# A change to a kernel

A Trainium2 kernel in raw Bass. Each change is traced through the code before it is run; then its result is given, and at the end why.

## The inputs

From the reference program:

~~~python
kernel_name = 'mk_dlrm_tower_d1_rec_r8_78c79f'
~~~

The reference program's inputs, by name, type and shape:

~~~text
dense_ctx: float32 [2048, 16]
ids: int32 [2048, 32]
tbl_0: float32 [1250, 64]
tbl_1: float32 [1250, 64]
tbl_2: float32 [125000, 64]
tbl_3: float32 [1250, 64]
tbl_4: float32 [1250, 64]
tbl_5: float32 [1250, 64]
tbl_6: float32 [1000, 64]
tbl_7: float32 [12500, 64]
tbl_8: float32 [1000, 64]
tbl_9: float32 [1000, 64]
tbl_10: float32 [1250, 64]
tbl_11: float32 [125000, 64]
tbl_12: float32 [125000, 64]
tbl_13: float32 [12500, 64]
tbl_14: float32 [12500, 64]
tbl_15: float32 [12500, 64]
tbl_16: float32 [12500, 64]
tbl_17: float32 [1000, 64]
tbl_18: float32 [1000, 64]
tbl_19: float32 [1250, 64]
tbl_20: float32 [1000, 64]
tbl_21: float32 [1250, 64]
tbl_22: float32 [1250, 64]
tbl_23: float32 [12500, 64]
tbl_24: float32 [1000, 64]
tbl_25: float32 [12500, 64]
tbl_26: float32 [1000, 64]
tbl_27: float32 [12500, 64]
tbl_28: float32 [1000, 64]
tbl_29: float32 [1000, 64]
tbl_30: float32 [1000, 64]
tbl_31: float32 [1000, 64]
W_top1: float32 [512, 512]
b_top1: float32 [512]
W_top2: float32 [512, 256]
b_top2: float32 [256]
W_top3: float32 [256, 1]
~~~

## The kernel

This version passes the check below. Parts that the changes do not touch are left out, as marked.

~~~python
from contextlib import ExitStack
import numpy as np
import concourse.bass as bass
from concourse import mybir
F32 = mybir.dt.float32
BF16 = mybir.dt.bfloat16
I32 = mybir.dt.int32
U32 = mybir.dt.uint32
ALU = mybir.AluOpType
ACT = mybir.ActivationFunctionType
AX = mybir.AxisListType
P = 128
BATCH = 2048
D = 64
TILES = BATCH // P
GROUPS = 4
GT = TILES // GROUPS
GB = GT * P
ROWS = [1250, 1250, 125000, 1250, 1250, 1250, 1000, 12500, 1000, 1000, 1250, 125000, 125000, 12500, 12500,
        12500, 12500, 1000, 1000, 1250, 1000, 1250, 1250, 12500, 1000, 12500, 1000, 12500, 1000, 1000, 1000, 1000]
FIELDS = len(ROWS)
SMALL = sorted((f for f in range(FIELDS) if ROWS[f] < 2000), key=lambda f: -ROWS[f])
MIDDLE = [f for f in range(FIELDS) if 2000 <= ROWS[f] < 20000]
LARGE = [f for f in range(FIELDS) if ROWS[f] >= 20000]
NSMALL, NBIG, NMID = len(SMALL), len(LARGE), len(MIDDLE)
NSTREAM = NSMALL + NMID
ORDER = SMALL + LARGE + MIDDLE
BIG0 = NSMALL
MID0 = NSMALL + NBIG
assert (NSMALL, NBIG, NMID) == (21, 3, 8)
HALF = P // 2
QA, QB = 20, 16
PACKS_A = -(-sum(ROWS[f] > HALF * QB for f in SMALL) // 2)
PACKS_B = -(-(NSMALL - 2 * PACKS_A) // 2)
PACKS = PACKS_A + PACKS_B
NA, NB = 2 * PACKS_A, NSMALL - 2 * PACKS_A
SROWS = PACKS_A * QA + PACKS_B * QB
CA_COLS = NA * QA
SCOLS = CA_COLS + NB * QB
SCOLS_PAD = 2 * SROWS
CHUNKS = 4
CROWS = SROWS // CHUNKS
QM = -(-12500 // P)
DH = D // 2
SLOT = QM * DH
NSLOT = 4
assert SROWS == 2 * QM and CROWS * D == SLOT and SLOT <= 2 * 2048
assert QA * HALF >= 1250 and QB * HALF >= 1000
Q = [QA] * NA + [QB] * NB + [QM] * NMID
FROWS = 3 * NSTREAM + 2
FPAD = 96
ONE = 3 * NSTREAM
assert FROWS <= FPAD
FEAT_BATCHES = [(0, GT), (GT, TILES - GT)]
FEAT_BANKS = [(0, 0, GT), (1, 0, GT), (0, GT, 6), (0, GT + 6, 6), (1, GT, 6), (1, GT + 6, 6)]
FEAT_NEEDS = [1, 2, 3, 3, 4, 4]
FEAT_BESIDE = {9: (2, 3), 12: (4, 5)}
DENSE = 16
H1, H2 = 512, 256
K1 = FIELDS * (FIELDS - 1) // 2 + DENSE
EARLY = K1 // 2
KE = EARLY // P
MT1, MT2 = H1 // P, H2 // P
MAGIC = 1.5 * 2.0 ** 23
def early_columns():
    c = [(i, 10 + j) for i in range(10) for j in range(10)]
    for a in (0, 10):
        c += [(a + i, a + 5 + j) for i in range(5) for j in range(5)]
    for d in range(1, 5):
        c += [(5 * b + i, 5 * b + i + d) for b in range(4) for i in range(5 - d)]
    c += [(i, 20) for i in range(20)]
    c += [(i, 21) for i in range(21)]
    return c + [(i, 22) for i in range(9)]
def late_columns():
    c = [(i, 22) for i in range(9, 22)] + [(i, 23) for i in range(23)]
    c += [(i, MID0 + m) for m in range(NMID - 1) for i in range(MID0)]
    c += [(24 + i, 27 + j) for i in range(3) for j in range(3)]
    for d in (1, 2):
        c += [(24 + 3 * b + i, 24 + 3 * b + i + d) for b in range(2) for i in range(3 - d)]
    c += [(i, 30) for i in range(24, 30)]
    return c + [(i, 31) for i in range(31)]
C_RECT, C_SQ, C_DIAG, C_20, C_21, C_22 = 16, 116, 166, 206, 226, 247
L_23, L_MID, L_RECT, L_DIAG, L_30, L_31 = 13, 36, 204, 213, 219, 225
assert len(early_columns()) + DENSE == EARLY and len(late_columns()) == K1 - EARLY
assert len(set(early_columns() + late_columns())) == K1 - DENSE
def pack_span(k):
    if k < PACKS_A:
        return 2 * QA * k, 2 * QA * (k + 1)
    a = CA_COLS + 2 * QB * (k - PACKS_A)
    return a, min(a + 2 * QB, SCOLS)
NI = PACKS + GT
SMALL_HOTS = GROUPS * NI
SMALL_PICKS = TILES
AHEAD = 36
def mid_hots(k):
    return SMALL_HOTS + 2 * GROUPS * k
def mid_picks(k):
    return SMALL_PICKS + GROUPS * k
def mid_hots_beside(g, m):
    return [(g, 2 * m), (g, 2 * m + 1)]
MID_PICKS = {(1, 3): 0, (2, 3): 1, (3, 3): 2}
PICKED_EARLY = len(MID_PICKS)
def l1_done(u):
    return MT1 * (u + 1) if u < GROUPS else MT1 * GROUPS + (MT1 + MT2) * (u - GROUPS) + MT1
def dlrm_tower(nc, dense, ids, qconst, hotc, maskc, small, mids, big, w1, b1, w2, b2, w3, out):
    ctx = ExitStack()
    with ctx:
        def sb(name, shape, dt):
            return ctx.enter_context(nc.sbuf_tensor(name, shape, dt))
        def ps(name, shape, dt=F32):
            return ctx.enter_context(nc.psum_tensor(name, shape, dt))
        def sem(name):
            return ctx.enter_context(nc.semaphore(name))
        slots = sb("slots", [P, NSLOT, SLOT], F32)
# ... lines 115 to 137 left out
        msums = sb("msums", [P, QM], F32)
        mparts = sb("mparts", [P, 2, 3, QM], BF16)
# ... lines 140 to 143 left out
        hots = [(area, area, lot, lot)[g][:, hot_at[g]:hot_at[g] + n_hot].bitcast(BF16).rearrange(
            "p (k b) -> p k b", k=PACKS) for g in range(GROUPS)]
        zE = area[:, 0:TILES * EARLY].rearrange("p (t k) -> p t k", t=TILES)
        zL = area[:, TILES * EARLY:TILES * EARLY + GT * EARLY].rearrange("p (t k) -> p t k", t=GT)
        rows = sb("rows", [P, NBIG, TILES, D], F32)
        hotm = sb("hotm", [P, 2, BATCH], BF16)
        masks = sb("masks", [P, 2, GT, SCOLS], BF16)
        maskm = sb("maskm", [P, 2, TILES, QM], BF16)
        prods = sb("prods", [P, TILES * QM], F32)
        prod = prods[:, 0:GT * SCOLS].rearrange("p (t c) -> p t c", t=GT)
        prodm = prods[:, :].rearrange("p (t q) -> p t q", t=TILES)
# ... lines 155 to 164 left out
        psL = ps("psL", [P, 2, 512])
# ... lines 166 to 171 left out
        d_dense = sem("d_dense")
        d_small = [sem(f"d_small{c}") for c in range(CHUNKS)]
        d_half = [sem(f"d_half{i}") for i in range(NSLOT)]
        d_sum = [sem(f"d_sum{i}") for i in range(NSLOT)]
        d_w1 = sem("d_w1")
        d_w2 = sem("d_w2")
        d_vec = sem("d_vec")
        d_big = [[sem(f"d_big{f}_{g}") for g in range(GROUPS)] for f in range(NBIG)]
# ... lines 180 to 186 left out
        dist_done = sem("dist_done")
        hot_done = sem("hot_done")
        small_summed = sem("small_summed")
        mid_summed = sem("mid_summed")
        parts_ready = sem("parts_ready")
        mparts_ready = sem("mparts_ready")
        picked = sem("picked")
        taken = sem("taken")
        zE_ready = sem("zE_ready")
        zL_body = sem("zL_body")
        zL_ready = sem("zL_ready")
# ... lines 198 to 205 left out
        y_copied = sem("y_copied")
        def z_bank(u, c):
            return psZ[:, 0, :] if u < GROUPS or c == 0 else psD[:, 0, :]
        block = ctx.enter_context(nc.Block())
        @block.sync
        def _(sp):
            sp.dma_start(ids_sb[:, :, :], ids).then_inc(d_ids, 16)
            sp.dma_start(q_sb[:, :, :], qconst).then_inc(d_q, 16)
            for c in range(CHUNKS):
                sp.dma_start(lot[:, c * SLOT:(c + 1) * SLOT],
                             small[:, c * SLOT:(c + 1) * SLOT]).then_inc(d_small[c], 16)
            for k in range(NMID):
                if k == NSLOT - 1:
                    sp.wait_ge(featT_done, len(FEAT_BANKS))
                if k >= NSLOT:
                    sp.wait_ge(mid_summed, k - NSLOT + 1)
                sp.dma_start(slots[:, k % NSLOT, :], mids[k][:, 0, :]).then_inc(d_half[k % NSLOT], 16)
                if k == 0:
                    sp.dma_start(dense_sb[:, :, :], dense).then_inc(d_dense, 16)
                    sp.dma_start(b1_sb[:, :], b1).then_inc(d_vec, 16)
                    sp.dma_start(b2_sb[:, :], b2).then_inc(d_vec, 16)
                    sp.dma_start(w3_sb[:, :], w3).then_inc(d_vec, 16)
                    sp.dma_start(w1_sb[:, :, :], w1).then_inc(d_w1, 16)
                if k == NSLOT:
                    sp.dma_start(w2_sb[:, :, :], w2).then_inc(d_w2, 16)
            sp.wait_ge(y_copied, 1)
            sp.dma_start(out, y_sb[:, :]).then_inc(d_out, 16)
            sp.wait_ge(d_out, 16)
        @block.gpsimd
        def _(pool):
            pool.memset(ident[:, :], 0.0).then_inc(ident_zero, 1)
            pool.memset(identb[:, :], 0.0).then_inc(ident_zero, 1)
            pool.wait_ge(ident_zero, 2)
            for m in (identb, ident):
                pool.affine_select(out=m[:, :], in_=m[:, :], compare_op=ALU.not_equal, fill=1.0, base=0,
                                   pattern=[[-1, P]], channel_multiplier=1).then_inc(ident_ready, 1)
            pool.wait_ge(d_ids, 16)
            def gather(f, t):
                pool.indirect_dma_start(
                    out=rows[:, f, t, :], out_offset=None, in_=big[f],
                    in_offset=bass.IndirectOffsetOnAxis(
                        ap=ids_sb[:, t, NSTREAM + f:NSTREAM + f + 1].bitcast(U32), axis=0),
                ).then_inc(d_big[f][t // GT], 16)
            def add_half_rows(k):
                i = k % NSLOT
                pool.wait_ge(d_half[i], 16 * (k // NSLOT + 1))
                pool.dma_start(slots[:, i, :], mids[k][:, 1, :], accum_op=ALU.add,
                               max_dma_last_dim=2 * SLOT).then_inc(d_sum[i], 16)
            for f in (0, 1):
                for t in range(TILES // 2):
                    gather(f, t)
            for t in range(TILES // 2, TILES // 2 + GT):
                gather(0, t)
            add_half_rows(0)
            add_half_rows(1)
            pool.wait_ge(picked, SMALL_PICKS)
            add_half_rows(2)
            for t in range(TILES // 2 + GT, TILES):
                gather(0, t)
            for t in range(TILES // 2, TILES):
                gather(1, t)
            add_half_rows(3)
            for t in range(TILES):
                gather(2, t)
                if t == 5:
                    add_half_rows(4)
                if t == 11:
                    add_half_rows(5)
            for k in range(6, NMID):
                add_half_rows(k)
        @block.scalar
        def _(act):
            n = 0
            act.dma_start(hotc_sb[:, :], hotc).then_inc(d_const, 16)
            act.dma_start(maskc_sb[:, :], maskc).then_inc(d_const, 16)
            def copy_feat(i):
                which, t0, nt = FEAT_BANKS[i]
                act.wait_ge(featT_done, i + 1)
                act.activation((featAT, featBT)[which][:, t0 * P:(t0 + nt) * P],
                               psH[0:FPAD, i % 2, :].bitcast(BF16)[:, 0:nt * P], ACT.Copy).then_inc(featT_copied, 1)
            def indicator(dst, cols, tiles=None):
                nonlocal n
                act.wait_ge(dist_done, n + 1)
                src = psD[:, n % 3, 0:cols]
                if tiles:
                    src = src.rearrange("p (t q) -> p t q", t=tiles)
                act.activation(dst, src, ACT.Relu, bias=1.0, scale=-1.0).then_inc(hot_done, 1)
                n += 1
            def small_hot(g, i):
                if g == 2 and i == 0:
                    act.wait_ge(small_summed, CHUNKS)
                if g >= 2 and i == PACKS:
                    act.wait_ge(taken, GT * (g - 1))
                if i < PACKS:
                    indicator(hots[g][:, i, :], GB)
                else:
                    indicator(masks[:, g % 2, i - PACKS, :], SCOLS)
            def mid_hot(k, i):
                if k >= 2 and i == 0:
                    act.wait_ge(taken, mid_picks(k - 1))
                if i < GROUPS:
                    indicator(hotm[:, k % 2, i * GB:(i + 1) * GB], GB)
                else:
                    indicator(maskm[:, k % 2, (i - GROUPS) * GT:(i - GROUPS + 1) * GT, :], GT * QM, GT)
            def copy_zT(u, c):
                if u >= 2:
                    act.wait_ge(h_done, l1_done(u - 2))
                act.wait_ge(zT_done, u * KE + c + 1)
                act.activation(zT[:, u % 2, c, :], z_bank(u, c), ACT.Copy).then_inc(zT_copied, 1)
            def early_part(u):
                for m in range(MT1):
                    for k, i in mid_hots_beside(u, m):
                        mid_hot(k, i)
                    act.wait_ge(h_done, MT1 * u + m + 1)
                    act.activation(h1part[:, u, m, :], psH[:, (MT1 * u + m) % 2, :], ACT.Identity,
                                   bias=b1_sb[:, m:m + 1]).then_inc(part_copied, 1)
                    if u + 1 < GROUPS and m >= MT1 - KE:
                        copy_zT(u + 1, m - (MT1 - KE))
# ... lines 324 to 333 left out
                copy_zT(0, c)
            for g in range(GROUPS):
                early_part(g)
            for k in range(GROUPS, NMID):
                for i in range(2 * GROUPS):
                    mid_hot(k, i)
            for c in range(KE):
# ... lines 341 to 358 left out
        def _(dve):
            v = nc.vector
            done = [0]
            def link(ins):
                done[0] += 1
                ins.then_inc(chain, 1)
                dve.wait_ge(chain, done[0])
            for ft in (featA, featB):
                v.memset(ft[:, :, ONE:FPAD], 1.0)
            link(v.memset(parts[:, :, :], 0.0))
            dve.wait_ge(d_ids, 16)
            dve.wait_ge(d_q, 16)
            def features(ft, t0, nt):
                x, x1, x2 = (ft[:, t0:t0 + nt, i * NSTREAM:(i + 1) * NSTREAM] for i in range(3))
                sq = tmp[2][:, t0:t0 + nt, :]
                link(v.tensor_tensor(sq, x, x, ALU.mult))
                link(v.tensor_copy(x1, sq))
                v.tensor_tensor(x2, sq, x1, ALU.subtract).then_inc(feat_ready, 1)
# ... lines 377 to 389 left out
            def halves(i, half):
                pp = slice(half * HALF, (half + 1) * HALF)
                na = 2 * QA * PACKS_A
                return (parts[pp, i, 0:na].rearrange("p (k h q) -> p k h q", h=2, q=QA)[:, :, half, :],
                        parts[pp, i, na:SCOLS_PAD].rearrange("p (k h q) -> p k h q", h=2, q=QB)[:, :, half, :])
            def small_rows(x, half):
                pp = slice(half * HALF, (half + 1) * HALF)
                na = QA * PACKS_A
                return (x[pp, 0:na].rearrange("p (k q) -> p k q", q=QA),
                        x[pp, na:SROWS].rearrange("p (k q) -> p k q", q=QB))
            def split_small():
                for i, src in ((0, sums), (1, rest)):
# ... lines 402 to 412 left out
                    else:
                        last.then_inc(parts_ready, 1)
            def small_take(g):
                dve.wait_ge(hot_done, NI * (g + 1))
                for t in range(GT):
                    n = g * GT + t
                    dve.wait_ge(picked, n + 1)
                    v.tensor_tensor(prod[:, t, :], psL[:, n % 2, 0:SCOLS], masks[:, g % 2, t, :],
                                    ALU.mult).then_inc(taken, 1)
                dve.wait_ge(taken, GT * (g + 1))
                tt = slice(g * GT, (g + 1) * GT)
                v.reduce_sum(s[:, tt, 0:NA], prod[:, :, 0:CA_COLS].rearrange("p t (f q) -> p t f q", q=QA),
                             axis=AX.X)
                link(v.reduce_sum(s[:, tt, NA:NSMALL],
                                  prod[:, :, CA_COLS:SCOLS].rearrange("p t (f q) -> p t f q", q=QB), axis=AX.X))
            def mid_sums(k):
                ms = msums[:, :]
                dve.wait_ge(d_sum[k % NSLOT], 16 * (k // NSLOT + 1))
                v.reduce_sum(ms, slots[:, k % NSLOT, :].rearrange("p (r d) -> p r d", d=DH),
                             axis=AX.X).then_inc(mid_summed, 1)
                dve.wait_ge(mid_summed, k + 1)
                if k >= 2:
                    dve.wait_ge(picked, mid_picks(k - 1))
                mrest = rest[:, 0:QM]
                link(v.tensor_copy(mparts[:, k % 2, 0, :], ms))
                link(v.tensor_tensor(mrest, ms, mparts[:, k % 2, 0, :], ALU.subtract))
                link(v.tensor_copy(mparts[:, k % 2, 1, :], mrest))
                v.tensor_tensor(mparts[:, k % 2, 2, :], mrest, mparts[:, k % 2, 1, :],
                                ALU.subtract).then_inc(mparts_ready, 1)
            def mid_product(k, g):
                n = mid_picks(k) + g
                tt = slice(g * GT, (g + 1) * GT)
                dve.wait_ge(picked, n + 1)
                v.tensor_tensor(prodm[:, tt, :], psL[:, n % 2, 0:GT * QM].rearrange("p (t q) -> p t q", t=GT),
                                maskm[:, k % 2, tt, :], ALU.mult).then_inc(taken, 1)
            def mid_take(k):
                dve.wait_ge(hot_done, mid_hots(k + 1))
                for g in range(GROUPS):
                    mid_product(k, g)
                dve.wait_ge(taken, mid_picks(k + 1))
                link(v.reduce_sum(s[:, :, MID0 + k:MID0 + k + 1], prodm, axis=AX.X))
            def last_take():
                k = NMID - 1
                dve.wait_ge(hot_done, mid_hots(k + 1))
                for g in range(GROUPS):
                    mid_product(k, g)
                    dve.wait_ge(taken, mid_picks(k) + g + 1)
                    tt = slice(g * GT, (g + 1) * GT)
                    link(v.reduce_sum(s[:, tt, FIELDS - 1:FIELDS], prodm[:, tt, :], axis=AX.X))
                    if g == 0:
                        late_last(0)
            def big_rows(f, g0, g1):
                for g in range(g0, g1):
                    dve.wait_ge(d_big[f][g], 16 * GT)
                tt = slice(g0 * GT, g1 * GT)
                link(v.reduce_sum(s[:, tt, BIG0 + f:BIG0 + f + 1], rows[:, f, tt, :], axis=AX.X))
            def outer(dst, tt, i0, ni, j0, nj):
                nt = tt.stop - tt.start
                return v.tensor_tensor(dst.rearrange("p t (i j) -> p t i j", j=nj),
                                       s[:, tt, i0:i0 + ni].unsqueeze(3).to_broadcast([P, nt, ni, nj]),
                                       s[:, tt, j0:j0 + nj].unsqueeze(2).to_broadcast([P, nt, ni, nj]), ALU.mult)
            def by_one(dst, tt, i0, ni, j):
                nt = tt.stop - tt.start
                return v.tensor_tensor(dst, s[:, tt, i0:i0 + ni],
                                       s[:, tt, j:j + 1].to_broadcast([P, nt, ni]), ALU.mult)
            def diagonal(dst, tt, i0, nb, b, d):
                x = s[:, tt, i0:i0 + nb * b].rearrange("p t (k i) -> p t k i", i=b)
                return v.tensor_tensor(dst.rearrange("p t (k i) -> p t k i", i=b - d),
                                       x[:, :, :, 0:b - d], x[:, :, :, d:b], ALU.mult)
            def early_small(tt):
                v.tensor_copy(zE[:, tt, 0:DENSE], dense_sb[:, tt, :])
                outer(zE[:, tt, C_RECT:C_SQ], tt, 0, 10, 10, 10)
                outer(zE[:, tt, C_SQ:C_SQ + 25], tt, 0, 5, 5, 5)
                outer(zE[:, tt, C_SQ + 25:C_DIAG], tt, 10, 5, 15, 5)
                c = C_DIAG
                for d in range(1, 5):
                    diagonal(zE[:, tt, c:c + 4 * (5 - d)], tt, 0, 4, 5, d)
                    c += 4 * (5 - d)
                by_one(zE[:, tt, C_20:C_21], tt, 0, 20, 20)
            def early_big(tt):
                by_one(zE[:, tt, C_21:C_22], tt, 0, 21, 21)
                by_one(zE[:, tt, C_22:EARLY], tt, 0, 9, 22).then_inc(zE_ready, 1)
            def late_body(g):
                tt = slice(g * GT, (g + 1) * GT)
                by_one(zL[:, :, 0:L_23], tt, 9, 13, 22)
                by_one(zL[:, :, L_23:L_MID], tt, 0, 23, 23)
                v.tensor_tensor(zL[:, :, L_MID:L_RECT].rearrange("p t (j i) -> p t j i", i=MID0),
                                s[:, tt, MID0:FIELDS - 1].unsqueeze(3).to_broadcast([P, GT, NMID - 1, MID0]),
                                s[:, tt, 0:MID0].unsqueeze(2).to_broadcast([P, GT, NMID - 1, MID0]), ALU.mult)
                outer(zL[:, :, L_RECT:L_DIAG], tt, 24, 3, 27, 3)
                diagonal(zL[:, :, L_DIAG:L_DIAG + 4], tt, 24, 2, 3, 1)
                diagonal(zL[:, :, L_DIAG + 4:L_30], tt, 24, 2, 3, 2)
                by_one(zL[:, :, L_30:L_31], tt, 24, 6, 30).then_inc(zL_body, 1)
            def late_last(g):
                tt = slice(g * GT, (g + 1) * GT)
                by_one(zL[:, :, L_31:EARLY], tt, 0, 31, 31).then_inc(zL_ready, 1)
            def late_z(g):
                dve.wait_ge(zT_done, KE * (GROUPS + g))
                late_body(g)
                late_last(g)
            def add_half(g, m):
                if g >= 2 and m == 0:
                    dve.wait_ge(h_done, l1_done(GROUPS + g - 2) + MT2)
                n = l1_done(GROUPS + g) - MT1 + m
                dve.wait_ge(h_done, n + 1)
                if g == 0 and m == 0:
                    dve.wait_ge(part_copied, MT1 * GROUPS)
                v.tensor_tensor(h1T[:, g % 2, m, :], psH[:, n % 2, :], h1part[:, g, m, :],
                                ALU.add).then_inc(h1_added, 1)
            first, second = slice(0, TILES // 2), slice(TILES // 2, TILES)
            for c in range(CHUNKS):
                dve.wait_ge(d_small[c], 16)
                rr = slice(c * CROWS, (c + 1) * CROWS)
                v.reduce_sum(sums[:, rr], small_sb[:, rr, :], axis=AX.X).then_inc(small_summed, 1)
            dve.wait_ge(small_summed, CHUNKS)
            split_small()
            small_take(0)
            small_take(1)
            dve.wait_ge(d_dense, 16)
            early_small(first)
            big_rows(0, 0, 2)
# ... lines 534 to 544 left out
            for k in range(2, NMID):
                mid_sums(k)
                mid_take(k - 1)
                if k == NMID - 2:
                    big_rows(2, 0, 4)
            late_body(0)
            last_take()
            for g in range(GROUPS):
                if 1 <= g < GROUPS - 2:
                    late_z(g + 1)
# ... lines 555 to 561 left out
        def _(pe):
            t_ = nc.tensor
            pe.wait_ge(ident_ready, 2)
            def feat_bank(i):
                which, t0, nt = FEAT_BANKS[i]
                pe.wait_ge(feat_ready, FEAT_NEEDS[i])
                if i >= 2:
                    pe.wait_ge(featT_copied, i - 1)
                o = psH[0:FPAD, i % 2, :].bitcast(BF16)
                for t in range(nt):
                    last = t_.transpose(o[:, t * P:(t + 1) * P], (featA, featB)[which][:, t0 + t, :], identb[:, :])
                last.then_inc(featT_done, 1)
            nd = 0
            def dist_bank():
                nonlocal nd
                if nd >= 3:
                    pe.wait_ge(hot_done, nd - 2)
                nd += 1
                return psD[:, (nd - 1) % 3, :]
            def small_dist(g, i):
                o = dist_bank()
                if i < PACKS:
                    t_.matmul(o, hotc_sb[:, i * P:(i + 1) * P], featAT[:, g * GB:(g + 1) * GB],
                              start=True, stop=True).then_inc(dist_done, 1)
                else:
                    c = (g * GT + i - PACKS) * P
                    t_.matmul(o[:, 0:SCOLS], featBT[:, c:c + P], maskc_sb[:, 0:SCOLS],
                              start=True, stop=True).then_inc(dist_done, 1)
            def mid_dist(k, i):
                o = dist_bank()
                if i < GROUPS:
                    t_.matmul(o, hotc_sb[:, (PACKS + k) * P:(PACKS + k + 1) * P],
                              featAT[:, i * GB:(i + 1) * GB], start=True, stop=True).then_inc(dist_done, 1)
                else:
                    for t in range(GT):
                        c = ((i - GROUPS) * GT + t) * P
                        last = t_.matmul(o[:, t * QM:(t + 1) * QM], featBT[:, c:c + P],
                                         maskc_sb[:, SCOLS + k * QM:SCOLS + (k + 1) * QM], start=True, stop=True)
                    last.then_inc(dist_done, 1)
            def small_pick(g, t):
                if t == 0:
                    pe.wait_ge(hot_done, NI * g + PACKS)
                n = g * GT + t
                if n >= 2:
                    pe.wait_ge(taken, n - 1)
                for k in range(PACKS):
                    c0, c1 = pack_span(k)
                    for i in range(3):
                        last = t_.matmul(psL[:, n % 2, c0:c1], hots[g][:, k, t * P:(t + 1) * P],
                                         parts[:, i, c0:c1], start=(i == 0), stop=(i == 2))
                last.then_inc(picked, 1)
            def mid_pick(k):
                pe.wait_ge(hot_done, mid_hots(k) + GROUPS)
                pe.wait_ge(mparts_ready, k + 1)
                for g in range(GROUPS):
                    n = mid_picks(k) + g
                    pe.wait_ge(taken, n - 1)
                    for t in range(GT):
                        c = (g * GT + t) * P
                        for i in range(3):
                            last = t_.matmul(psL[:, n % 2, t * QM:(t + 1) * QM], hotm[:, k % 2, c:c + P],
                                             mparts[:, k % 2, i, :], start=(i == 0), stop=(i == 2))
                    last.then_inc(picked, 1)
            def transposes(u, c):
                z = zE[:, u * GT:(u + 1) * GT, :] if u < GROUPS else zL
                if u < GROUPS and c == 0:
                    pe.wait_ge(zE_ready, u // 2 + 1)
                if u >= GROUPS:
                    pe.wait_ge(zL_body if c == 0 else zL_ready, u - GROUPS + 1)
                n = u * KE + c
                if u > GROUPS or (u == GROUPS and c == 0):
                    pe.wait_ge(zT_copied, n - 1 if u > GROUPS else n)
                elif u == GROUPS:
                    pe.wait_ge(hot_done, mid_hots(NMID))
                elif n >= 1:
                    pe.wait_ge(zT_copied, n)
                for t in range(GT):
                    last = t_.transpose(z_bank(u, c)[:, t * P:(t + 1) * P], z[:, t, c * P:(c + 1) * P], ident[:, :])
                last.then_inc(zT_done, 1)
            def h_bank_free(n):
                r = n - 2
                if r < 0:
                    return
                if r < MT1 * GROUPS:
                    pe.wait_ge(part_copied, r + 1)
                    return
                g, i = divmod(r - MT1 * GROUPS, MT1 + MT2)
                if i < MT1:
                    pe.wait_ge(h1_added, g * MT1 + i + 1)
                else:
                    pe.wait_ge(h2_ready, g * MT2 + i - MT1 + 1)
            def layer1(u, m):
                n = l1_done(u) - MT1 + m
                h_bank_free(n)
                k0 = 0 if u < GROUPS else KE
                for c in range(KE):
                    pe.wait_ge(zT_copied, u * KE + c + 1)
                    last = t_.matmul(psH[:, n % 2, :], w1_sb[:, k0 + c, m * P:(m + 1) * P], zT[:, u % 2, c, :],
                                     start=(c == 0), stop=(c == KE - 1))
                last.then_inc(h_done, 1)
            def layer2(g, m):
                n = l1_done(GROUPS + g) + m
                h_bank_free(n)
                for c in range(MT1):
                    pe.wait_ge(h1_ready, MT1 * g + c + 1)
                    last = t_.matmul(psH[:, n % 2, :], w2_sb[:, c, m * P:(m + 1) * P], h1T[:, g % 2, c, :],
                                     start=(c == 0), stop=(c == MT1 - 1))
                last.then_inc(h_done, 1)
            def layer3(g):
                if g == 0:
                    pe.wait_ge(taken, mid_picks(NMID))
                pe.wait_ge(h2_ready, MT2 * (g + 1))
                for t in range(GT):
                    for c in range(MT2):
                        last = t_.matmul(psY[:, g * GT + t:g * GT + t + 1], h2T[:, c, t * P:(t + 1) * P],
                                         w3_sb[:, c:c + 1], start=(c == 0), stop=(c == MT2 - 1))
                last.then_inc(y_done, 1)
            feat_bank(0)
            feat_bank(1)
            pe.wait_ge(d_const, 32)
            pe.wait_ge(featT_copied, 2)
            for i in range(NI):
                if i in FEAT_BESIDE:
                    for bank in FEAT_BESIDE[i]:
                        feat_bank(bank)
                small_dist(0, i)
            pe.wait_ge(featT_copied, len(FEAT_BANKS))
            for n_d in range(NI, AHEAD):
                small_dist(*divmod(n_d, NI))
            pe.wait_ge(parts_ready, 1)
            for n_p in range(2 * GT + 2):
                small_pick(*divmod(n_p, GT))
                for n_d in (AHEAD + 2 * n_p, AHEAD + 2 * n_p + 1):
                    small_dist(*divmod(n_d, NI))
            for n_d in range(AHEAD + 2 * (2 * GT + 2), SMALL_HOTS):
                small_dist(*divmod(n_d, NI))
            pe.wait_ge(d_w1, 16)
            for c in range(KE):
                transposes(0, c)
            for g in range(GROUPS):
                for m in range(MT1):
# ... lines 703 to 708 left out
                    if g == 0 and m == 2:
                        for t in range(GT):
                            small_pick(3, t)
                    if g + 1 < GROUPS and m >= MT1 - KE:
                        transposes(g + 1, m - (MT1 - KE))
                    if (g, m) in MID_PICKS:
                        mid_pick(MID_PICKS[g, m])
            for k in range(GROUPS, NMID):
                for i in range(2 * GROUPS):
                    mid_dist(k, i)
                    if i == GROUPS - 1:
                        mid_pick(k - 1)
            mid_pick(NMID - 1)
            pe.wait_ge(d_w2, 16)
            for c in range(KE):
                transposes(GROUPS, c)
# ... lines 725 to 765 left out
def kernel(**inputs):
# ... lines 767 to 769 left out
    from concourse.bass_utils import run_bass_kernel_spmd as _run
    def arr(name):
        return np.asarray(inputs[name])
    def padded(f, parts, q):
        t = arr(f"tbl_{f}")
        full = np.zeros((parts * q, D), t.dtype)
        full[:t.shape[0]] = t
        return full.reshape(parts, q * D)
# ... lines 778 to 785 left out
    rows = list(range(K1 - DENSE, K1))
    for i, j in early_columns() + late_columns():
        a, b = sorted((ORDER[i], ORDER[j]))
        rows.append(first[a] + b - a - 1)
    arrays = {
        "dense": arr("dense_ctx").reshape(P, TILES, DENSE),
        "ids": arr("ids")[:, SMALL + MIDDLE + LARGE].reshape(P, TILES, FIELDS),
        "qconst": qconst, "hotc": hotc, "maskc": maskc,
        "small": np.concatenate(small, axis=1),
    }
    for k in range(NMID):
        arrays[f"mid{k}"] = padded(MIDDLE[k], P, QM).reshape(P, QM, 2, DH).transpose(0, 2, 1, 3).reshape(P, 2, SLOT)
    for n, f in enumerate(LARGE):
        arrays[f"big{n}"] = arr(f"tbl_{f}")
    arrays["w1"] = arr("W_top1")[rows].reshape(K1 // P, P, H1).transpose(1, 0, 2)
    arrays["b1"] = arr("b_top1").reshape(MT1, P).T
    arrays["w2"] = arr("W_top2").reshape(MT1, P, H2).transpose(1, 0, 2)
    arrays["b2"] = arr("b_top2").reshape(MT2, P).T
    arrays["w3"] = arr("W_top3").reshape(MT2, P).T
    arrays = {k: np.ascontiguousarray(a) for k, a in arrays.items()}
    nc = _bacc.Bacc("TRN2", target_bir_lowering=False, num_devices=1)
    ap = {k: nc.dram_tensor(f"in_{k}", a.shape, _mybir.dt.from_np(a.dtype), kind="ExternalInput").ap()
          for k, a in arrays.items()}
    out = nc.dram_tensor("out_y", (P, TILES), _mybir.dt.float32, kind="ExternalOutput").ap()
# ... lines 810 to 815 left out
~~~

## The check

Each version is built for the chip and then run in the instruction-level simulator with its race detector on. The run must end, and the outputs must be finite and agree with the reference within bounds. A version can fail by a data race, a semaphore race, a deadlock, NaN or inf, wrong values, a read of memory that it has not written, or a refusal by the build. The simulator fills memory that was never written with NaN and refuses most reads of bytes that still belong to an earlier tile. The race detector takes semaphore waits and drains, with what follows from them, as order. Queue order serves between TensorE's matmuls and transposes, except in the row-tile case below; on another engine it does not order a compute instruction's write after an earlier compute instruction's read, whatever the distance. It also counts as data races, when nothing orders them, two engines on one PSUM bank and 32-partition quadrant, reads included; two matmuls from different row tiles of one tiling mode into one bank and quadrant; and two Pool instructions in which different Q7 cores both read or both write the same 16 partitions, the cores being counted from each operand's start partition. A wait on an engine's compute instruction covers its earlier compute instructions. Most reads of SBUF or PSUM bytes last written under another tensor's name are refused, padding included.

## Change 1, to the kernel above

~~~diff
--- before.py
+++ after.py
@@ -19,15 +19,19 @@
 ROWS = [1250, 1250, 125000, 1250, 1250, 1250, 1000, 12500, 1000, 1000, 1250, 125000, 125000, 12500, 12500,
         12500, 12500, 1000, 1000, 1250, 1000, 1250, 1250, 12500, 1000, 12500, 1000, 12500, 1000, 1000, 1000, 1000]
 FIELDS = len(ROWS)
+NMID = 5
+NFIRST = 2
 SMALL = sorted((f for f in range(FIELDS) if ROWS[f] < 2000), key=lambda f: -ROWS[f])
 MIDDLE = [f for f in range(FIELDS) if 2000 <= ROWS[f] < 20000]
 LARGE = [f for f in range(FIELDS) if ROWS[f] >= 20000]
-NSMALL, NBIG, NMID = len(SMALL), len(LARGE), len(MIDDLE)
+GATHERED = LARGE + MIDDLE[NMID:]
+NSMALL, NBIG = len(SMALL), len(GATHERED)
 NSTREAM = NSMALL + NMID
-ORDER = SMALL + LARGE + MIDDLE
+ORDER = SMALL + GATHERED[:NFIRST] + MIDDLE[:NMID] + GATHERED[NFIRST:]
 BIG0 = NSMALL
-MID0 = NSMALL + NBIG
-assert (NSMALL, NBIG, NMID) == (21, 3, 8)
+MID0 = NSMALL + NFIRST
+LAST0 = MID0 + NMID
+assert (NSMALL, NBIG, NMID, LAST0) == (21, 6, 5, 28)
 HALF = P // 2
 QA, QB = 20, 16
 PACKS_A = -(-sum(ROWS[f] > HALF * QB for f in SMALL) // 2)
@@ -41,10 +45,10 @@
 CHUNKS = 4
 CROWS = SROWS // CHUNKS
 QM = -(-12500 // P)
-DH = D // 2
-SLOT = QM * DH
+QH = QM // 2
+SLOT = QH * D
 NSLOT = 4
-assert SROWS == 2 * QM and CROWS * D == SLOT and SLOT <= 2 * 2048
+assert SROWS == 2 * QM and CROWS == QH and QM % 2 == 0
 assert QA * HALF >= 1250 and QB * HALF >= 1000
 Q = [QA] * NA + [QB] * NB + [QM] * NMID
 FROWS = 3 * NSTREAM + 2
@@ -72,15 +76,13 @@
     c += [(i, 21) for i in range(21)]
     return c + [(i, 22) for i in range(9)]
 def late_columns():
-    c = [(i, 22) for i in range(9, 22)] + [(i, 23) for i in range(23)]
-    c += [(i, MID0 + m) for m in range(NMID - 1) for i in range(MID0)]
-    c += [(24 + i, 27 + j) for i in range(3) for j in range(3)]
-    for d in (1, 2):
-        c += [(24 + 3 * b + i, 24 + 3 * b + i + d) for b in range(2) for i in range(3 - d)]
-    c += [(i, 30) for i in range(24, 30)]
-    return c + [(i, 31) for i in range(31)]
+    c = [(i, 22) for i in range(9, 22)]
+    c += [(i, MID0 + m) for m in range(NMID) for i in range(MID0)]
+    c += [(MID0 + i, MID0 + i + d) for d in range(1, NMID) for i in range(NMID - d)]
+    c += [(i, j) for j in range(LAST0, FIELDS) for i in range(LAST0)]
+    return c + [(LAST0 + i, LAST0 + i + d) for d in range(1, 4) for i in range(4 - d)]
 C_RECT, C_SQ, C_DIAG, C_20, C_21, C_22 = 16, 116, 166, 206, 226, 247
-L_23, L_MID, L_RECT, L_DIAG, L_30, L_31 = 13, 36, 204, 213, 219, 225
+L_MID, L_DIAG, L_LAST, L_TRI = 13, 128, 138, 250
 assert len(early_columns()) + DENSE == EARLY and len(late_columns()) == K1 - EARLY
 assert len(set(early_columns() + late_columns())) == K1 - DENSE
 def pack_span(k):
@@ -98,8 +100,8 @@
     return SMALL_PICKS + GROUPS * k
 def mid_hots_beside(g, m):
     return [(g, 2 * m), (g, 2 * m + 1)]
-MID_PICKS = {(1, 3): 0, (2, 3): 1, (3, 3): 2}
-PICKED_EARLY = len(MID_PICKS)
+MID_PICKS = {(1, 3): [(0, 0)], (2, 0): [(0, 1)], (2, 1): [(0, 2)], (2, 2): [(0, 3)],
+             (3, 0): [(1, 0)], (3, 1): [(1, 1)], (3, 2): [(1, 2)], (3, 3): [(1, 3)]}
 def l1_done(u):
     return MT1 * (u + 1) if u < GROUPS else MT1 * GROUPS + (MT1 + MT2) * (u - GROUPS) + MT1
 def dlrm_tower(nc, dense, ids, qconst, hotc, maskc, small, mids, big, w1, b1, w2, b2, w3, out):
@@ -145,7 +147,11 @@
             "p (k b) -> p k b", k=PACKS) for g in range(GROUPS)]
         zE = area[:, 0:TILES * EARLY].rearrange("p (t k) -> p t k", t=TILES)
         zL = area[:, TILES * EARLY:TILES * EARLY + GT * EARLY].rearrange("p (t k) -> p t k", t=GT)
-        rows = sb("rows", [P, NBIG, TILES, D], F32)
+        rows_first = sb("rows_first", [P, NFIRST, TILES, D], F32)
+        n_last = (NBIG - NFIRST) * GT * D
+        rows_early = sb("rows_early", [P, 2 * n_last], F32)
+        rows_last = [(rows_early, slots[:, 2, :])[g // 2][:, g % 2 * n_last:(g % 2 + 1) * n_last].rearrange(
+            "p (f t d) -> p f t d", f=NBIG - NFIRST, t=GT) for g in range(GROUPS)]
         hotm = sb("hotm", [P, 2, BATCH], BF16)
         masks = sb("masks", [P, 2, GT, SCOLS], BF16)
         maskm = sb("maskm", [P, 2, TILES, QM], BF16)
@@ -172,7 +178,6 @@
         d_dense = sem("d_dense")
         d_small = [sem(f"d_small{c}") for c in range(CHUNKS)]
         d_half = [sem(f"d_half{i}") for i in range(NSLOT)]
-        d_sum = [sem(f"d_sum{i}") for i in range(NSLOT)]
         d_w1 = sem("d_w1")
         d_w2 = sem("d_w2")
         d_vec = sem("d_vec")
@@ -187,7 +192,7 @@
         dist_done = sem("dist_done")
         hot_done = sem("hot_done")
         small_summed = sem("small_summed")
-        mid_summed = sem("mid_summed")
+        half_summed = sem("half_summed")
         parts_ready = sem("parts_ready")
         mparts_ready = sem("mparts_ready")
         picked = sem("picked")
@@ -206,6 +211,9 @@
         y_copied = sem("y_copied")
         def z_bank(u, c):
             return psZ[:, 0, :] if u < GROUPS or c == 0 else psD[:, 0, :]
+        def half_rows(h):
+            return (msums[:, QH * (h % 2):QH * (h % 2 + 1)],
+                    slots[:, h % NSLOT, :].rearrange("p (r d) -> p r d", d=D))
         block = ctx.enter_context(nc.Block())
         @block.sync
         def _(sp):
@@ -214,19 +222,19 @@
             for c in range(CHUNKS):
                 sp.dma_start(lot[:, c * SLOT:(c + 1) * SLOT],
                              small[:, c * SLOT:(c + 1) * SLOT]).then_inc(d_small[c], 16)
-            for k in range(NMID):
-                if k == NSLOT - 1:
+            for h in range(2 * NMID):
+                if h == NSLOT - 1:
                     sp.wait_ge(featT_done, len(FEAT_BANKS))
-                if k >= NSLOT:
-                    sp.wait_ge(mid_summed, k - NSLOT + 1)
-                sp.dma_start(slots[:, k % NSLOT, :], mids[k][:, 0, :]).then_inc(d_half[k % NSLOT], 16)
-                if k == 0:
+                if h >= NSLOT:
+                    sp.wait_ge(half_summed, h - NSLOT + 1)
+                sp.dma_start(slots[:, h % NSLOT, :], mids[h // 2][:, h % 2, :]).then_inc(d_half[h % NSLOT], 16)
+                if h == 1:
                     sp.dma_start(dense_sb[:, :, :], dense).then_inc(d_dense, 16)
                     sp.dma_start(b1_sb[:, :], b1).then_inc(d_vec, 16)
                     sp.dma_start(b2_sb[:, :], b2).then_inc(d_vec, 16)
                     sp.dma_start(w3_sb[:, :], w3).then_inc(d_vec, 16)
                     sp.dma_start(w1_sb[:, :, :], w1).then_inc(d_w1, 16)
-                if k == NSLOT:
+                if h == 2 * NMID - 1:
                     sp.dma_start(w2_sb[:, :, :], w2).then_inc(d_w2, 16)
             sp.wait_ge(y_copied, 1)
             sp.dma_start(out, y_sb[:, :]).then_inc(d_out, 16)
@@ -242,37 +250,26 @@
             pool.wait_ge(d_ids, 16)
             def gather(f, t):
                 pool.indirect_dma_start(
-                    out=rows[:, f, t, :], out_offset=None, in_=big[f],
+                    out=rows_first[:, f, t, :] if f < NFIRST else rows_last[t // GT][:, f - NFIRST, t % GT, :],
+                    out_offset=None, in_=big[f],
                     in_offset=bass.IndirectOffsetOnAxis(
                         ap=ids_sb[:, t, NSTREAM + f:NSTREAM + f + 1].bitcast(U32), axis=0),
                 ).then_inc(d_big[f][t // GT], 16)
-            def add_half_rows(k):
-                i = k % NSLOT
-                pool.wait_ge(d_half[i], 16 * (k // NSLOT + 1))
-                pool.dma_start(slots[:, i, :], mids[k][:, 1, :], accum_op=ALU.add,
-                               max_dma_last_dim=2 * SLOT).then_inc(d_sum[i], 16)
             for f in (0, 1):
                 for t in range(TILES // 2):
                     gather(f, t)
             for t in range(TILES // 2, TILES // 2 + GT):
                 gather(0, t)
-            add_half_rows(0)
-            add_half_rows(1)
-            pool.wait_ge(picked, SMALL_PICKS)
-            add_half_rows(2)
             for t in range(TILES // 2 + GT, TILES):
                 gather(0, t)
             for t in range(TILES // 2, TILES):
                 gather(1, t)
-            add_half_rows(3)
-            for t in range(TILES):
-                gather(2, t)
-                if t == 5:
-                    add_half_rows(4)
-                if t == 11:
-                    add_half_rows(5)
-            for k in range(6, NMID):
-                add_half_rows(k)
+            for g in range(GROUPS):
+                if g == 2:
+                    pool.wait_ge(half_summed, 2 * NMID - 3)
+                for f in range(NFIRST, NBIG):
+                    for t in range(g * GT, (g + 1) * GT):
+                        gather(f, t)
         @block.scalar
         def _(act):
             n = 0
@@ -427,10 +424,11 @@
                                   prod[:, :, CA_COLS:SCOLS].rearrange("p t (f q) -> p t f q", q=QB), axis=AX.X))
             def mid_sums(k):
                 ms = msums[:, :]
-                dve.wait_ge(d_sum[k % NSLOT], 16 * (k // NSLOT + 1))
-                v.reduce_sum(ms, slots[:, k % NSLOT, :].rearrange("p (r d) -> p r d", d=DH),
-                             axis=AX.X).then_inc(mid_summed, 1)
-                dve.wait_ge(mid_summed, k + 1)
+                for h in (2 * k, 2 * k + 1):
+                    dve.wait_ge(d_half[h % NSLOT], 16 * (h // NSLOT + 1))
+                    dst, src = half_rows(h)
+                    v.reduce_sum(dst, src, axis=AX.X).then_inc(half_summed, 1)
+                dve.wait_ge(half_summed, 2 * k + 2)
                 if k >= 2:
                     dve.wait_ge(picked, mid_picks(k - 1))
                 mrest = rest[:, 0:QM]
@@ -451,21 +449,11 @@
                     mid_product(k, g)
                 dve.wait_ge(taken, mid_picks(k + 1))
                 link(v.reduce_sum(s[:, :, MID0 + k:MID0 + k + 1], prodm, axis=AX.X))
-            def last_take():
-                k = NMID - 1
-                dve.wait_ge(hot_done, mid_hots(k + 1))
-                for g in range(GROUPS):
-                    mid_product(k, g)
-                    dve.wait_ge(taken, mid_picks(k) + g + 1)
-                    tt = slice(g * GT, (g + 1) * GT)
-                    link(v.reduce_sum(s[:, tt, FIELDS - 1:FIELDS], prodm[:, tt, :], axis=AX.X))
-                    if g == 0:
-                        late_last(0)
             def big_rows(f, g0, g1):
                 for g in range(g0, g1):
                     dve.wait_ge(d_big[f][g], 16 * GT)
                 tt = slice(g0 * GT, g1 * GT)
-                link(v.reduce_sum(s[:, tt, BIG0 + f:BIG0 + f + 1], rows[:, f, tt, :], axis=AX.X))
+                link(v.reduce_sum(s[:, tt, BIG0 + f:BIG0 + f + 1], rows_first[:, f, tt, :], axis=AX.X))
             def outer(dst, tt, i0, ni, j0, nj):
                 nt = tt.stop - tt.start
                 return v.tensor_tensor(dst.rearrange("p t (i j) -> p t i j", j=nj),
@@ -492,20 +480,31 @@
             def early_big(tt):
                 by_one(zE[:, tt, C_21:C_22], tt, 0, 21, 21)
                 by_one(zE[:, tt, C_22:EARLY], tt, 0, 9, 22).then_inc(zE_ready, 1)
+            def tall(dst, tt, i1, j0, nj):
+                nt = tt.stop - tt.start
+                return v.tensor_tensor(dst.rearrange("p t (j i) -> p t j i", i=i1),
+                                       s[:, tt, j0:j0 + nj].unsqueeze(3).to_broadcast([P, nt, nj, i1]),
+                                       s[:, tt, 0:i1].unsqueeze(2).to_broadcast([P, nt, nj, i1]), ALU.mult)
             def late_body(g):
                 tt = slice(g * GT, (g + 1) * GT)
-                by_one(zL[:, :, 0:L_23], tt, 9, 13, 22)
-                by_one(zL[:, :, L_23:L_MID], tt, 0, 23, 23)
-                v.tensor_tensor(zL[:, :, L_MID:L_RECT].rearrange("p t (j i) -> p t j i", i=MID0),
-                                s[:, tt, MID0:FIELDS - 1].unsqueeze(3).to_broadcast([P, GT, NMID - 1, MID0]),
-                                s[:, tt, 0:MID0].unsqueeze(2).to_broadcast([P, GT, NMID - 1, MID0]), ALU.mult)
-                outer(zL[:, :, L_RECT:L_DIAG], tt, 24, 3, 27, 3)
-                diagonal(zL[:, :, L_DIAG:L_DIAG + 4], tt, 24, 2, 3, 1)
-                diagonal(zL[:, :, L_DIAG + 4:L_30], tt, 24, 2, 3, 2)
-                by_one(zL[:, :, L_30:L_31], tt, 24, 6, 30).then_inc(zL_body, 1)
+                by_one(zL[:, :, 0:L_MID], tt, 9, 13, 22)
+                tall(zL[:, :, L_MID:L_DIAG], tt, MID0, MID0, NMID).then_inc(zL_body, 1)
+                c = L_DIAG
+                for d in range(1, NMID):
+                    diagonal(zL[:, :, c:c + NMID - d], tt, MID0, 1, NMID, d)
+                    c += NMID - d
             def late_last(g):
                 tt = slice(g * GT, (g + 1) * GT)
-                by_one(zL[:, :, L_31:EARLY], tt, 0, 31, 31).then_inc(zL_ready, 1)
+                for f in range(NFIRST, NBIG):
+                    dve.wait_ge(d_big[f][g], 16 * GT)
+                link(v.reduce_sum(s[:, tt, LAST0:FIELDS].rearrange("p t f -> p f t"), rows_last[g],
+                                  axis=AX.X))
+                tall(zL[:, :, L_LAST:L_TRI], tt, LAST0, LAST0, 4)
+                c = L_TRI
+                for d in range(1, 4):
+                    last = diagonal(zL[:, :, c:c + 4 - d], tt, LAST0, 1, 4, d)
+                    c += 4 - d
+                last.then_inc(zL_ready, 1)
             def late_z(g):
                 dve.wait_ge(zT_done, KE * (GROUPS + g))
                 late_body(g)
@@ -545,10 +544,9 @@
             for k in range(2, NMID):
                 mid_sums(k)
                 mid_take(k - 1)
-                if k == NMID - 2:
-                    big_rows(2, 0, 4)
+            mid_take(NMID - 1)
             late_body(0)
-            last_take()
+            late_last(0)
             for g in range(GROUPS):
                 if 1 <= g < GROUPS - 2:
                     late_z(g + 1)
@@ -610,18 +608,18 @@
                         last = t_.matmul(psL[:, n % 2, c0:c1], hots[g][:, k, t * P:(t + 1) * P],
                                          parts[:, i, c0:c1], start=(i == 0), stop=(i == 2))
                 last.then_inc(picked, 1)
-            def mid_pick(k):
-                pe.wait_ge(hot_done, mid_hots(k) + GROUPS)
-                pe.wait_ge(mparts_ready, k + 1)
-                for g in range(GROUPS):
-                    n = mid_picks(k) + g
-                    pe.wait_ge(taken, n - 1)
-                    for t in range(GT):
-                        c = (g * GT + t) * P
-                        for i in range(3):
-                            last = t_.matmul(psL[:, n % 2, t * QM:(t + 1) * QM], hotm[:, k % 2, c:c + P],
-                                             mparts[:, k % 2, i, :], start=(i == 0), stop=(i == 2))
-                    last.then_inc(picked, 1)
+            def mid_pick(k, g):
+                if g == 0:
+                    pe.wait_ge(hot_done, mid_hots(k) + GROUPS)
+                    pe.wait_ge(mparts_ready, k + 1)
+                n = mid_picks(k) + g
+                pe.wait_ge(taken, n - 1)
+                for t in range(GT):
+                    c = (g * GT + t) * P
+                    for i in range(3):
+                        last = t_.matmul(psL[:, n % 2, t * QM:(t + 1) * QM], hotm[:, k % 2, c:c + P],
+                                         mparts[:, k % 2, i, :], start=(i == 0), stop=(i == 2))
+                last.then_inc(picked, 1)
             def transposes(u, c):
                 z = zE[:, u * GT:(u + 1) * GT, :] if u < GROUPS else zL
                 if u < GROUPS and c == 0:
@@ -711,14 +709,15 @@
                             small_pick(3, t)
                     if g + 1 < GROUPS and m >= MT1 - KE:
                         transposes(g + 1, m - (MT1 - KE))
-                    if (g, m) in MID_PICKS:
-                        mid_pick(MID_PICKS[g, m])
-            for k in range(GROUPS, NMID):
-                for i in range(2 * GROUPS):
-                    mid_dist(k, i)
-                    if i == GROUPS - 1:
-                        mid_pick(k - 1)
-            mid_pick(NMID - 1)
+                    for k, b in MID_PICKS.get((g, m), []):
+                        mid_pick(k, b)
+            for b in range(GROUPS):
+                mid_pick(2, b)
+            for i in range(2 * GROUPS):
+                mid_dist(NMID - 1, i)
+            for k in range(3, NMID):
+                for b in range(GROUPS):
+                    mid_pick(k, b)
             pe.wait_ge(d_w2, 16)
             for c in range(KE):
                 transposes(GROUPS, c)
@@ -789,13 +788,13 @@
         rows.append(first[a] + b - a - 1)
     arrays = {
         "dense": arr("dense_ctx").reshape(P, TILES, DENSE),
-        "ids": arr("ids")[:, SMALL + MIDDLE + LARGE].reshape(P, TILES, FIELDS),
+        "ids": arr("ids")[:, SMALL + MIDDLE[:NMID] + GATHERED].reshape(P, TILES, FIELDS),
         "qconst": qconst, "hotc": hotc, "maskc": maskc,
         "small": np.concatenate(small, axis=1),
     }
     for k in range(NMID):
-        arrays[f"mid{k}"] = padded(MIDDLE[k], P, QM).reshape(P, QM, 2, DH).transpose(0, 2, 1, 3).reshape(P, 2, SLOT)
-    for n, f in enumerate(LARGE):
+        arrays[f"mid{k}"] = padded(MIDDLE[k], P, QM).reshape(P, 2, SLOT)
+    for n, f in enumerate(GATHERED):
         arrays[f"big{n}"] = arr(f"tbl_{f}")
     arrays["w1"] = arr("W_top1")[rows].reshape(K1 // P, P, H1).transpose(1, 0, 2)
     arrays["b1"] = arr("b_top1").reshape(MT1, P).T
~~~

### Trace

1. The hunks, in order.
- Constants: NMID 8→5, NFIRST=2, GATHERED of six tables, new ORDER, MID0=23, LAST0=28.
- Slots: QH=49, SLOT=49·64=3136 (98·32=3136 before).
- late_columns and the L_ offsets are rewritten.
- MID_PICKS now spreads single (k, g) picks; PICKED_EARLY goes.
- Buffers: rows becomes rows_first, rows_early, and rows_last over rows_early and slots[:, 2, :].
- Semaphores: d_sum goes; mid_summed becomes half_summed; d_big grows to 6×4.
- SP loads ten half tables; Pool loses its accumulating DMAs and gathers six tables.
- Vector: mid_sums, late_body and late_last change; last_take goes.
- PE: mid_pick(k, g), its call sites and the closing loop.
- Host: ids order, mid layout, gathered tables.

2. Columns. late_columns has 13 + 5·23 = 128, then 4+3+2+1 = 138, then 4·28 = 250, then 3+2+1 = 256. These equal L_MID.. L_TRI and EARLY = 256. `tall` puts j outside and i inside, as the list does. s holds 0..20 small, 21..22 first gathered, 23..27 middle, 28..31 last, which is ORDER. ids are SMALL+5+6 = 32 columns, and `NSTREAM + f` reaches 26..31. Indices agree. The host constants in `lookup_constants` are left out and not judged.

3. Half tables. h runs 0..9. h=0: slot 0, no wait. h=4: slot 0 again, behind `half_summed, 1`. h=9: slot 1, behind half_summed 6, which mid_sums(2) gives. Vector waits `d_half[h % NSLOT], 16 * (h // NSLOT + 1)`, so 16, 32, and 48 for h=8. Each slot has one load in flight, because the reload waits for the sum of the earlier one. Closed. msums is overwritten only after `link` has waited for its readers.

4. Does slot 2 get gathered into while a half table is in it? Slot 2 carries h=2 and h=6 only; h=10 does not exist. Pool waits `half_summed, 2 * NMID - 3` = 7, the increment of h=6's reduce. 2·1024 = 2048 elements fit in 3136. late_last waits 64 on each of d_big[2..5][g]. That wait closes both the reuse and the read.

5. zL. zL_body fires after columns 0..127 are written; transposes with c=0 read 0..127. The rest, 128..255, is read behind zL_ready, whose instruction comes last in late_last. The read of s[28:32] follows `link(v.reduce_sum(...))`. Ordered.

6. Does the spread of mid picks still fit the waits on ScalarE? The printed ACT line, which the diff leaves alone, is `if k >= 2 and i == 0: act.wait_ge(taken, mid_picks(k - 1))`. For k=2 that is mid_picks(1) = 16 + 4 = 20. early_part(2), m=0 calls `mid_hots_beside(2, 0)` = (2,0), (2,1) first, so this wait stands in front of the activation that copies psH for (2,0) and raises part_copied to 9.

7. Who brings taken to 20? Small products give 16. The products of k=0 are n=16..19, each behind `dve.wait_ge(picked, n + 1)`. So taken=20 needs picked=20, the pick (0,3). MID_PICKS now places it at `(2, 2): [(0, 3)]`; before, the whole of table 0 was picked at (1,3), ahead of all of u=2.

8. What does PE pass before that pick? Its loop body for (g, m) has lines 703 to 708 left out. layer1's calls for u < GROUPS are not printed elsewhere in the loop, so they should lie in those lines, ahead of the pick. The trips:
- (1,3): layer1 n=7; pick (0,0), n=16, waits taken 15.
- (2,0): n=8 needs part_copied 7, from early_part(1). Pick (0,1), n=17, waits taken 16.
- (2,1): n=9 needs part_copied 8, the last of early_part(1). Pick (0,2), n=18, waits taken 17, available from mid_take(0).
- (2,2): n=10, r=8, so `pe.wait_ge(part_copied, r + 1)` is 9. That copy is the one ACT holds behind taken 20 in step 6.

ACT waits for taken 20; Vector waits for picked 20 to make it; PE waits for part_copied 9 before issuing that pick. The three form a cycle: taken stops at 19 at most.

9. Could the left-out lines break the cycle? The distance banks tie the same knot: the psD bank cycle makes the k=2 distances, numbered from nd=76, wait `hot_done, nd - 2`. The fourth of them, nd=79, needs hot_done 77, which is mid_hot(2,0), the blocked instruction. If the distances run beside their indicators, as `mid_hots_beside` indicates, PE stops even at (2,1), with pick (0,2) not yet issued. Escaping would require layer1(2,2) to sit after the pick, yet no printed line there calls it. ACT's wait itself is fully printed, and no other instruction increments taken.

10. Does the same hold for k=3? mid_hot(3,0) waits taken 24 at early_part(3), m=0, while picks (1,2) and (1,3) come at (3,2) and (3,3); layer1(3,2), n=14, needs part_copied 13, the copy of (3,0). The same knot a second time. The closing part is sound: the picks of table 2 precede mid_dist(4, ·), matching the ACT wait taken 28.

11. Other places. The removed add_half_rows takes its d_half and `picked, SMALL_PICKS` waits along with its own DMAs. d_w2 comes after h=9, needing half_summed 6, which a run past step 8 would reach. The reduce into "p f t" is a 3-D strided output on SBUF, along the free dimension, legal on VectorE.

12. Weighing: columns, slots, gathers and zL hold. The finding is the circular wait of steps 6 to 8, which no schedule avoids: it consists of semaphore values and in-order streams, and the Trainium skill's overview has each engine run its own instruction stream, synchronised only through semaphores. The forecast is a hang at u=2, with ACT at taken ≥ 20, Vector at picked and PE at part_copied or hot_done.

Verdict before the run: it deadlocks (chance of passing: 5 in 100).

### Result

The version deadlocked.

~~~text
DeadlockException: Deadlock detected!
simulate(): machine quiescent with 10 timeline(s) still parked — deadlock:
  Core 0: DVE waits for PE, PE waits for ACT, ACT waits for DVE.
  Core 0: DVE is stuck at I-934 (TensorTensor, kernel.py:444): picked (Sem152) is 18 and must be >= 19. PE I-2026 (Matmult, kernel.py:620) would add 1, but comes 15 instructions after I-2008, where PE is stuck; 17 more instructions would add to it.
  Core 0: PE is stuck at I-2008 (Matmult, kernel.py:591): hot_done (Sem147) is 76 and must be >= 77. ACT I-589 (Activation, kernel.py:289) would add 1, but comes 1 instruction after I-588, where ACT is stuck; 23 more instructions would add to it.
  Core 0: ACT is stuck at I-588 (EventSemaphore, just before kernel.py:289): taken (Sem153) is 18 and must be >= 20. DVE I-934 (TensorTensor, kernel.py:444) would add 1, but DVE is stuck at it; 17 more instructions would add to it.
  Core 0: SP is stuck at I-77 (DMACopy, kernel.py:230): half_summed (Sem149) is 4 and must be >= 5. DVE I-941 (TensorReduce, kernel.py:430) would add 1, but comes 4 instructions after I-934, where DVE is stuck; 5 more instructions would add to it.
  Core 0: PL is stuck at I-290 (RegisterMove, just before kernel.p
~~~

## Trying a fix

Steps 6, 7 and 9 found it. ACT awaits taken 20; DVE awaits picked 19 for product (0,2); PE awaits hot_done 77 for nd=79, ahead of pick (0,2). Step 10 names the same knot for table 1. Each table must be picked before the blocked distances.

~~~diff
--- before.py
+++ after.py
@@ -101,6 +101,6 @@
 def mid_hots_beside(g, m):
     return [(g, 2 * m), (g, 2 * m + 1)]
-MID_PICKS = {(1, 3): [(0, 0)], (2, 0): [(0, 1)], (2, 1): [(0, 2)], (2, 2): [(0, 3)],
-             (3, 0): [(1, 0)], (3, 1): [(1, 1)], (3, 2): [(1, 2)], (3, 3): [(1, 3)]}
+MID_PICKS = {(1, 3): [(0, 0), (0, 1)], (2, 0): [(0, 2), (0, 3)], (2, 1): [(1, 0)],
+             (2, 2): [(1, 1)], (2, 3): [(1, 2)], (3, 0): [(1, 3)]}
 def l1_done(u):
     return MT1 * (u + 1) if u < GROUPS else MT1 * GROUPS + (MT1 + MT2) * (u - GROUPS) + MT1
~~~

Table 0 is now picked by (2,0), before nd=79, so taken reaches 20; table 1 is picked by (3,0), before nd=87, so taken reaches 24. The order of picks is unchanged, and pick 22 can get taken 21 because mid_sums(2) needs only picked 20. No storage is added. The remaining risk is a second fault in the late gathers or the left-out host constants, which the hang hid; success is likely. Chance of passing: 83 in 100.

The patched version passed the check.

The message shows the first knot and the pass bears out its cure; the second knot is read from the code, and the pass shows that the patched version does not meet it. All picks of tables 0 and 1 now precede the distances that need them. That nd=87 comes after (3,0) rests on the left-out lines 703 to 708, by the pattern that `mid_hots_beside` and the place of nd=79 indicate. It adds no wait; it gives up the one-pick-per-step spread and the picks beside (3,1) to (3,3). No run tested table 1's part alone, and the patched version was not run on a chip. The forecast's "needs only picked 20" holds of the picks alone: `mid_sums(2)` also waits for `d_half` and `half_summed`.

## Why change 1 failed

The rule is in the code: each engine runs its stream in order, and a wait for a full count must not stand, through other engines, ahead of an instruction that the count needs. The Trainium skill's overview says that engines synchronise only through semaphores.

Before the change the same ACT wait stood, but `mid_pick(0)` issued all four picks at (1,3). By the same rule a chip should hang too; this was not run on one.

The trace in hindsight. Steps 6, 7 and 9 decided it; step 9 gave the exact stop: "PE stops even at (2,1), with pick (0,2) not yet issued".

Step 8 is false for the actual run in placing the stop at (2,2) behind part_copied 9: its "Pick (0,2), n=18, waits taken 17, available from mid_take(0)" is never reached. Its "Vector waits for picked 20" is likewise not where Vector stopped, which was picked 19. The bound "19 at most" still holds, and step 9 had already corrected PE's place.

Steps 8 and 9 rested on left-out lines for where `layer1` and the distances are called; the message confirms the distances. The second knot in step 10 was never reached by the failing run; the patched version issues pick (1,3) at (3,0), ahead of it. The last sentence of step 4 is loose: the reuse of slot 2 is closed by Pool's `half_summed` wait, while the `d_big` waits in `late_last` close only the read.

To carry over. When a change delays or spreads instructions that feed a semaphore, find each engine that waits for the full count and check that the producer issues all of them before its own first wait that depends, directly or through another engine, on something that engine does only after that full-count wait, bank-ring waits such as `hot_done, nd - 2` included.
